# Start-up and tail of the raw Bass mixture-of-experts kernel: first up-projection order, split of weight slice 1, last F-slice in column halves

A Trainium2 kernel in raw Bass, reviewed for correctness before it was run.

## The reference

~~~python
import numpy as np
import jax
import jax.numpy as jnp
def _softmax(x, axis=-1):
    return jax.nn.softmax(x, axis=axis)
def _gelu(x):
    return jax.nn.gelu(x, approximate=True)
def _silu(x):
    return jax.nn.silu(x)
def _sigmoid(x):
    return jax.nn.sigmoid(x)
def _layernorm(x, axis=-1, eps=1e-05):
    m = jnp.mean(x, axis=axis, keepdims=True)
    v = jnp.var(x, axis=axis, keepdims=True)
    return (x - m) / jnp.sqrt(v + eps)
def _scatter_add(tgt, idx, src, axis=0):
    return tgt.at[idx].add(src)
def _segment_sum(src, seg, n):
    return jax.ops.segment_sum(src, seg, n)
kernel_name = 'mk_cond_resid_d1_seqx_r4_d18104'
def setup_inputs(seed: int=0):
    np.random.seed(seed)
    _w = jnp.asarray
    def _rec_inputs():
        import jax
        import jax.numpy as jnp
        _rk = jax.random.key(seed)
        x = -0.0005207 + 1.001 * jax.random.normal(jax.random.fold_in(_rk, 1), (64, 64, 256), jnp.float32)
        _lenS = 64 - jax.random.randint(jax.random.fold_in(_rk, 7), (64,), 0, max(1, 64 // 4) + 1, jnp.int32)
        _lenS2 = 64 - jax.random.randint(jax.random.fold_in(_rk, 8), (64,), 0, max(1, 64 // 4) + 1, jnp.int32)
        fside_Bx8_0 = jax.random.uniform(jax.random.fold_in(_rk, 11), (64, 8), jnp.float32, 0.0, 0.556406)
        condB_sharedgateprob = jax.random.uniform(jax.random.fold_in(_rk, 12), (64,), jnp.float32, 0.0, 0.794948)
        return (x, fside_Bx8_0, condB_sharedgateprob)
    x, fside_Bx8_0, condB_sharedgateprob = _rec_inputs()
    def _L0_cond_setup():
        import jax, jax.numpy as jnp
        import numpy as np
        E, B, S, D, F = (8, 2, 256, 256, 1024)
        key = jax.random.key(seed)
        ks = jax.random.split(key, 9)
        sc_d = 1.0 / np.sqrt(D)
        sc_f = 1.0 / np.sqrt(F)
        hidden_states = jax.random.normal(ks[0], (B, S, D), dtype=jnp.float32)
        gating_probs = jax.nn.softmax(jax.random.normal(ks[1], (B, E), dtype=jnp.float32), axis=-1)
        shared_gate_prob = jax.nn.sigmoid(jax.random.normal(ks[2], (B, 1), dtype=jnp.float32))
        Wg = jax.random.normal(ks[3], (E, D, F), dtype=jnp.float32) * sc_d
        Wu = jax.random.normal(ks[4], (E, D, F), dtype=jnp.float32) * sc_d
        Wd = jax.random.normal(ks[5], (E, F, D), dtype=jnp.float32) * sc_f
        Sg = jax.random.normal(ks[6], (D, F), dtype=jnp.float32) * sc_d
        Su = jax.random.normal(ks[7], (D, F), dtype=jnp.float32) * sc_d
        Sd = jax.random.normal(ks[8], (F, D), dtype=jnp.float32) * sc_f
        return {'hidden_states': hidden_states, 'gating_probs': gating_probs, 'shared_gate_prob': shared_gate_prob, 'Wg': Wg, 'Wu': Wu, 'Wd': Wd, 'Sg': Sg, 'Su': Su, 'Sd': Sd}
    _L0_cond_all = _L0_cond_setup()
    _L0_cond_in = {k: v for k, v in _L0_cond_all.items() if k in ('Wg', 'Wu', 'Wd', 'Sg', 'Su', 'Sd')}
    del _L0_cond_all
    return {'x': x, 'fside_Bx8_0': fside_Bx8_0, 'condB_sharedgateprob': condB_sharedgateprob, 'L0_cond_Wg': _L0_cond_in['Wg'], 'L0_cond_Wu': _L0_cond_in['Wu'], 'L0_cond_Wd': _L0_cond_in['Wd'], 'L0_cond_Sg': _L0_cond_in['Sg'], 'L0_cond_Su': _L0_cond_in['Su'], 'L0_cond_Sd': _L0_cond_in['Sd']}
def reference(x, fside_Bx8_0, condB_sharedgateprob, L0_cond_Wg, L0_cond_Wu, L0_cond_Wd, L0_cond_Sg, L0_cond_Su, L0_cond_Sd):
    import jax
    import jax.numpy as jnp
    def _L0_cond_ref(hidden_states, gating_probs, shared_gate_prob, Wg, Wu, Wd, Sg, Su, Sd):
        import jax, jax.numpy as jnp
        import numpy as np
        E, B, S, D, F = (8, 2, 256, 256, 1024)
        h = hidden_states
        g = jnp.einsum('bsd,edf->ebsf', h, Wg)
        u = jnp.einsum('bsd,edf->ebsf', h, Wu)
        expert_outs = jnp.einsum('ebsf,efd->ebsd', jax.nn.silu(g) * u, Wd)
        expert_output = jnp.einsum('be,ebsd->bsd', gating_probs, expert_outs)
        shared = jnp.einsum('bsf,fd->bsd', jax.nn.silu(h @ Sg) * (h @ Su), Sd)
        sg = shared_gate_prob[:, :, None]
        return (1.0 - sg) * expert_output + sg * shared
    x = x + _L0_cond_ref(x, fside_Bx8_0, condB_sharedgateprob[:, None], L0_cond_Wg, L0_cond_Wu, L0_cond_Wd, L0_cond_Sg, L0_cond_Su, L0_cond_Sd)
    return x
_drawn_inputs = setup_inputs
def setup_inputs(seed=0):
    import zlib
    import numpy as np
    out = dict(_drawn_inputs(seed))
    spreads = {}
    factors = {}
    for name, (base, spread) in spreads.items():
        noise = np.random.default_rng([zlib.crc32(name.encode()), seed]).standard_normal(out[name].shape)
        drawn = base * np.exp(spread * noise) if base else spread * noise
        out[name] = jnp.asarray(drawn.astype(out[name].dtype))
    for name, factor in factors.items():
        out[name] = (out[name] * factor).astype(out[name].dtype)
    return out
~~~

## The kernel before

This version passed the check below.

~~~python
from contextlib import ExitStack
import concourse.bass as bass
from concourse import mybir
F32 = mybir.dt.float32
F32R = mybir.dt.float32r
ALU = mybir.AluOpType
ACT = mybir.ActivationFunctionType
P = 128
TB = 512
WARM = 7
def not_first(b):
    return not (isinstance(b, int) and b == 0)
def moe_program(nc, x_dram, gating_dram, shared_dram, w_dram, out_dram):
    NT, _, K, _ = x_dram.shape
    NE, NF, _, SLICE = w_dram.shape
    BATCH = shared_dram.shape[0]
    SEQ = NT * TB // BATCH
    BPB = TB // SEQ
    NB = NE * NT
    D = K * P
    with ExitStack() as ctx:
        def sb(name, shape, dt=F32):
            return ctx.enter_context(nc.sbuf_tensor(name, shape, dt))
        def sem(name):
            return ctx.enter_context(nc.semaphore(name))
        out_acc = sb("out_acc", [P, NT * K * TB])
        x_hi = sb("x_hi", [P, NT * K * TB], F32R)
        x_lo = sb("x_lo", [P, NT * K * TB], F32R)
        w_stage = sb("w_stage", [P, NF, SLICE])
        w_hi = sb("w_hi", [P, NF, SLICE], F32R)
        w_lo = sb("w_lo", [P, NF, SLICE], F32R)
        h = sb("h", [P, 2, TB])
        h_hi = sb("h_hi", [P, 2, TB], F32R)
        h_lo = sb("h_lo", [P, 2, TB], F32R)
        scaled = sb("scaled", [P, K * TB])
        zero = sb("zero", [P, 1])
        silu_of_zero = sb("silu_of_zero", [P, 1])
        warm = sb("warm", [P, TB], F32R)
        gates = sb("gates", [P, BATCH, NE - 1])
        coef = sb("coef", [P, NE * BATCH])
        one_minus = sb("one_minus", [P, BATCH])
        g_ps = ctx.enter_context(nc.psum_tensor("g_ps", [P, 2, TB], F32))
        u_ps = ctx.enter_context(nc.psum_tensor("u_ps", [P, 2, TB], F32))
        down_ps = ctx.enter_context(nc.psum_tensor("down_ps", [P, K, TB], F32))
        x0_landed = [sem(f"x0_landed{k}") for k in range(K)]
        w0_gate_landed = sem("w0_gate_landed")
        w0_rest_landed = sem("w0_rest_landed")
        x_landed = [sem(f"x_landed{t}") for t in range(1, NT)]
        w_landed = [sem(f"w_landed{s}") for s in range(NF)]
        gates_landed = sem("gates_landed")
        gates_step = sem("gates_step")
        coef_ready = sem("coef_ready")
        zero_set = sem("zero_set")
        warm_set = sem("warm_set")
        x0_hi_done = sem("x0_hi_done")
        x0_ready = sem("x0_ready")
        w0_gate_hi_done = sem("w0_gate_hi_done")
        w0_gate_ready = sem("w0_gate_ready")
        w0_rest_hi_done = sem("w0_rest_hi_done")
        x_hi_done = sem("x_hi_done")
        x_ready = sem("x_ready")
        w_hi_done = sem("w_hi_done")
        w_ready = sem("w_ready")
        g_done = sem("g_done")
        u_done = sem("u_done")
        silu_done = sem("silu_done")
        h_done = sem("h_done")
        h_hi_done = sem("h_hi_done")
        h_lo_done = sem("h_lo_done")
        down_done = sem("down_done")
        scaled_done = sem("scaled_done")
        acc_done = sem("acc_done")
        last_down = sem("last_down")
        last_scaled = sem("last_scaled")
        last_acc = sem("last_acc")
        stored = sem("stored")
        block = ctx.enter_context(nc.Block())
        XB = K * TB
        GATE = K * P
        @block.sync
        def _(sp):
            def load_x(t):
                sp.dma_start(out_acc[:, t * XB:(t + 1) * XB],
                             x_dram[t].rearrange("p k n -> p (k n)")).then_inc(x_landed[t - 1], 16)
            sp.dma_start(w_stage[:, 0, :GATE], w_dram[0, 0][:, :GATE]).then_inc(w0_gate_landed, 16)
            sp.dma_start(out_acc[:, TB:XB], x_dram[0][:, 1:].rearrange("p k n -> p (k n)")).then_inc(x0_landed[1], 16)
            for s in range(1, NF):
                sp.dma_start(w_stage[:, s, :], w_dram[0, s]).then_inc(w_landed[s], 16)
            sp.dma_start(gates[:].rearrange("p b e -> p (b e)"),
                         gating_dram.rearrange("b e -> (b e)").partition_broadcast(P)).then_inc(gates_landed, 16)
            sp.dma_start(coef[:, (NE - 1) * BATCH:], shared_dram.partition_broadcast(P)).then_inc(gates_landed, 16)
            for t in range(1, NT):
                load_x(t)
            with sp.Fori(1, NE) as e:
                for s in range(NF):
                    sp.wait_ge(w_ready, (e - 1) * NF + (s + 1))
                    sp.dma_start(w_stage[:, s, :],
                                 w_dram[bass.ds(e, 1), s].rearrange("a p n -> (a p) n")).then_inc(w_landed[s], 16)
            for t in range(NT - 1):
                sp.wait_ge(acc_done, NB - NT + t + 1)
                sp.dma_start(out_dram[t].rearrange("p k n -> p (k n)"),
                             out_acc[:, t * XB:(t + 1) * XB]).then_inc(stored, 16)
            for d in range(K):
                sp.wait_ge(last_acc, d + 1)
                c = (NT - 1) * XB + d * TB
                sp.dma_start(out_dram[NT - 1][:, d], out_acc[:, c:c + TB]).then_inc(stored, 16)
            sp.wait_ge(stored, 16 * (NT - 1 + K))
        @block.gpsimd
        def _(pool):
            def split_x(t):
                c = slice(t * XB, (t + 1) * XB)
                pool.wait_ge(x_landed[t - 1], 16)
                nc.gpsimd.tensor_copy(x_hi[:, c], out_acc[:, c]).then_inc(x_hi_done, 1)
                pool.wait_ge(x_hi_done, t)
                nc.gpsimd.tensor_tensor(x_lo[:, c], out_acc[:, c], x_hi[:, c].bitcast(F32),
                                        ALU.subtract).then_inc(x_ready, 1)
            def split_slice(s, done):
                nc.gpsimd.tensor_tensor(w_hi[:, s, :], w_stage[:, s, :], zero[:, 0:1].to_broadcast([P, SLICE]),
                                        ALU.subtract).then_inc(w_hi_done, 1)
                pool.wait_ge(w_hi_done, done + 1)
                nc.gpsimd.tensor_tensor(w_lo[:, s, :], w_stage[:, s, :], w_hi[:, s, :].bitcast(F32),
                                        ALU.subtract).then_inc(w_ready, 1)
            nc.gpsimd.memset(zero[:], 0.0).then_inc(zero_set, 1)
            for s in range(1, NF):
                pool.wait_ge(w_landed[s], 16)
                nc.gpsimd.tensor_copy(w_hi[:, s, :], w_stage[:, s, :]).then_inc(w_hi_done, 1)
            pool.wait_ge(x_ready, 1)
            for t in range(1, NT):
                split_x(t)
            pool.wait_ge(zero_set, 1)
            with pool.Fori(1, NE) as e:
                for s in range(NF):
                    pool.wait_ge(w_landed[s], e * 16 + (16 if s else 0))
                    pool.wait_ge(down_done, e * (NT * NF) + (s + 1 - NF))
                    split_slice(s, e * NF + (s - 1))
        @block.tensor
        def _(pe):
            def product(out, weight, hi, lo, first, last):
                nc.tensor.matmul(out, weight[0], hi, start=first, stop=False)
                nc.tensor.matmul(out, weight[0], lo, start=False, stop=False)
                return nc.tensor.matmul(out, weight[1], hi, start=False, stop=last)
            def tile(s, c):
                return w_hi[:, s, c * P:(c + 1) * P], w_lo[:, s, c * P:(c + 1) * P]
            def up_product(ps, s, c0, k, t):
                x = bass.ds(t * XB + k * TB, TB)
                return product(ps[:, s % 2, :], tile(s, c0 + k), x_hi[:, x], x_lo[:, x], k == 0, k == K - 1)
            def up(s, b, t):
                pe.wait_ge(w_ready, (b // NT) * NF + (s + 1))
                if s == 0:
                    pe.wait_ge(x_ready, t + 1)
                for ps, read, done, c0 in ((g_ps, silu_done, g_done, 0), (u_ps, h_done, u_done, K)):
                    if s >= 2 or not_first(b):
                        pe.wait_ge(read, b * NF + (s - 1))
                    for k in range(K):
                        last = up_product(ps, s, c0, k, t)
                    last.then_inc(done, 1)
            def first_up():
                pe.wait_ge(w0_gate_ready, 1)
                for k in range(K):
                    if k < K - 1:
                        pe.wait_ge(x0_ready, k + 1)
                    else:
                        pe.wait_ge(x_ready, 1)
                    last = up_product(g_ps, 0, 0, k, 0)
                last.then_inc(g_done, 1)
                pe.wait_ge(w_ready, 1)
                for k in range(K):
                    last = up_product(u_ps, 0, K, k, 0)
                last.then_inc(u_done, 1)
            def down(s, b, parts=False):
                pe.wait_ge(h_lo_done, b * NF + (s + 1))
                if s == 0 and not_first(b):
                    pe.wait_ge(scaled_done, b)
                for d in range(K):
                    last = product(down_ps[:, d, :], tile(s, 2 * K + d), h_hi[:, s % 2, :], h_lo[:, s % 2, :],
                                   s == 0, s == NF - 1)
                    if parts:
                        last.then_inc(last_down, 1)
                if not parts:
                    last.then_inc(down_done, 1)
            def rest(b, t):
                for s in range(1, NF):
                    up(s, b, t)
                    down(s - 1, b)
            def block_of(b):
                rest(b, b % NT)
                up(0, b + 1, (b + 1) % NT)
                down(NF - 1, b)
            pe.wait_ge(warm_set, 1)
            for _ in range(WARM):
                nc.tensor.matmul(down_ps[:, 0, :], warm[:, :P], warm[:], start=True, stop=True)
            first_up()
            block_of(0)
            with pe.Fori(1, NB - 1) as b:
                block_of(b)
            rest(NB - 1, NT - 1)
            down(NF - 1, NB - 1, parts=True)
        @block.scalar
        def _(act):
            def step(s, b):
                early = s < 2 and not not_first(b)
                act.wait_ge(g_done, b * NF + (s + 1))
                if not early:
                    act.wait_ge(h_lo_done, b * NF + (s - 1))
                nc.scalar.activation(h[:, s % 2, :], g_ps[:, s % 2, :], ACT.Silu).then_inc(silu_done, 1)
                act.wait_ge(h_done, b * NF + (s + 1))
                if not early:
                    act.wait_ge(down_done, b * NF + (s - 1))
                nc.scalar.copy(h_hi[:, s % 2, :], h[:, s % 2, :]).then_inc(h_hi_done, 1)
            def rest(b):
                for s in range(1, NF):
                    step(s, b)
            act.dma_start(out_acc[:, :TB], x_dram[0][:, 0]).then_inc(x0_landed[0], 16)
            act.dma_start(w_stage[:, 0, GATE:], w_dram[0, 0][:, GATE:]).then_inc(w0_rest_landed, 16)
            act.wait_ge(warm_set, 1)
            nc.scalar.activation(silu_of_zero[:], warm[:, 0:1].bitcast(F32), ACT.Silu)
            for k in range(K):
                act.wait_ge(x0_landed[k], 16)
                nc.scalar.copy(x_hi[:, k * TB:(k + 1) * TB], out_acc[:, k * TB:(k + 1) * TB]).then_inc(x0_hi_done, 1)
            act.wait_ge(w0_rest_landed, 16)
            nc.scalar.copy(w_hi[:, 0, GATE:], w_stage[:, 0, GATE:]).then_inc(w0_rest_hi_done, 1)
            step(0, 0)
            rest(0)
            with act.Fori(1, NB) as b:
                step(0, b)
                rest(b)
        @block.vector
        def _(dve):
            def step(s, b):
                dve.wait_ge(u_done, b * NF + (s + 1))
                dve.wait_ge(silu_done, b * NF + (s + 1))
                nc.vector.tensor_tensor(h[:, s % 2, :], u_ps[:, s % 2, :], h[:, s % 2, :],
                                        ALU.mult).then_inc(h_done, 1)
                dve.wait_ge(h_hi_done, b * NF + (s + 1))
                nc.vector.tensor_tensor(h_lo[:, s % 2, :], h[:, s % 2, :], h_hi[:, s % 2, :].bitcast(F32),
                                        ALU.subtract).then_inc(h_lo_done, 1)
            def finish(b, t):
                dve.wait_ge(down_done, b * NF + NF)
                c = coef[:, bass.ds(b * BPB, BPB)]
                c = bass.AP(c.tensor, c.offset, [c.ap[0], [0, K], c.ap[1], [0, SEQ]])
                split = "p (k b n) -> p k b n"
                nc.vector.tensor_tensor(scaled[:].rearrange(split, k=K, b=BPB),
                                        down_ps[:].rearrange("p k (b n) -> p k b n", b=BPB), c,
                                        ALU.mult).then_inc(scaled_done, 1)
                acc = out_acc[:, bass.ds(t * XB, XB)]
                dve.wait_ge(scaled_done, b + 1)
                nc.vector.tensor_tensor(acc, acc, scaled[:], ALU.add).then_inc(acc_done, 1)
            def lo(dst, whole, hi, done):
                nc.vector.tensor_tensor(dst, whole, hi.bitcast(F32), ALU.subtract).then_inc(done, 1)
            def slice_lo(s):
                dve.wait_ge(w_hi_done, s)
                lo(w_lo[:, s, :], w_stage[:, s, :], w_hi[:, s, :], w_ready)
            def coefficients():
                dve.wait_ge(gates_landed, 32)
                shared = coef[:, (NE - 1) * BATCH:]
                nc.vector.tensor_scalar(one_minus[:], shared, -1.0, 1.0, ALU.mult, ALU.add).then_inc(gates_step, 1)
                dve.wait_ge(gates_step, 1)
                for e in range(NE - 1):
                    last = nc.vector.tensor_tensor(coef[:, e * BATCH:(e + 1) * BATCH], gates[:, :, e], one_minus[:],
                                                   ALU.mult)
                last.then_inc(coef_ready, 1)
            nc.vector.memset(warm[:].bitcast(F32), 0.0).then_inc(warm_set, 1)
            dve.wait_ge(w0_gate_landed, 16)
            nc.vector.tensor_copy(w_hi[:, 0, :GATE], w_stage[:, 0, :GATE]).then_inc(w0_gate_hi_done, 1)
            dve.wait_ge(w0_gate_hi_done, 1)
            lo(w_lo[:, 0, :GATE], w_stage[:, 0, :GATE], w_hi[:, 0, :GATE], w0_gate_ready)
            for k in range(K):
                dve.wait_ge(x0_hi_done, k + 1)
                c = slice(k * TB, (k + 1) * TB)
                lo(x_lo[:, c], out_acc[:, c], x_hi[:, c], x0_ready if k < K - 1 else x_ready)
            dve.wait_ge(w0_rest_hi_done, 1)
            lo(w_lo[:, 0, GATE:], w_stage[:, 0, GATE:], w_hi[:, 0, GATE:], w_ready)
            for s in range(NF):
                if s + 1 < NF:
                    slice_lo(s + 1)
                step(s, 0)
            coefficients()
            step(0, 1)
            dve.wait_ge(coef_ready, 1)
            finish(0, 0)
            with dve.Fori(1, NB - 1) as b:
                for s in range(1, NF):
                    step(s, b)
                step(0, b + 1)
                finish(b, b % NT)
            for s in range(1, NF):
                step(s, NB - 1)
            for d in range(K):
                dve.wait_ge(last_down, d + 1)
                part = scaled[:, d * TB:(d + 1) * TB]
                c = coef[:, (NB - 1) * BPB:]
                c = bass.AP(c.tensor, c.offset, [c.ap[0], c.ap[1], [0, SEQ]])
                split = "p (b n) -> p b n"
                nc.vector.tensor_tensor(part.rearrange(split, b=BPB), down_ps[:, d, :].rearrange(split, b=BPB), c,
                                        ALU.mult).then_inc(last_scaled, 1)
                acc = out_acc[:, (NT - 1) * XB + d * TB:(NT - 1) * XB + (d + 1) * TB]
                dve.wait_ge(last_scaled, d + 1)
                nc.vector.tensor_tensor(acc, acc, part, ALU.add).then_inc(last_acc, 1)
def kernel(x, fside_Bx8_0, condB_sharedgateprob, L0_cond_Wg, L0_cond_Wu, L0_cond_Wd, L0_cond_Sg, L0_cond_Su,
           L0_cond_Sd):
    import numpy as np
    import concourse.bacc as bacc
    from concourse.bass_utils import run_bass_kernel_spmd
    x, gating, shared, wg, wu, wd, sg, su, sd = (np.asarray(a) for a in (
        x, fside_Bx8_0, condB_sharedgateprob, L0_cond_Wg, L0_cond_Wu, L0_cond_Wd, L0_cond_Sg, L0_cond_Su,
        L0_cond_Sd))
    D, F = sg.shape
    K, NF, NE = D // P, F // P, wg.shape[0] + 1
    NT = x.size // D // TB
    xt = np.ascontiguousarray(x.reshape(NT, TB, K, P).transpose(0, 3, 2, 1))
    def columns(w, s):
        w = np.concatenate([w, s[None]]).reshape(NE, K, P, NF, P)
        return w.transpose(0, 3, 2, 1, 4)
    down = np.concatenate([wd, sd[None]]).reshape(NE, NF, P, K, P)
    w = np.concatenate([columns(wg, sg), columns(wu, su), down], axis=3)
    w = np.ascontiguousarray(w.reshape(NE, NF, P, 3 * K * P))
    nc = bacc.Bacc("TRN2", target_bir_lowering=False, num_devices=1)
    arrays = {"x_t": xt, "gating": np.ascontiguousarray(gating), "shared": np.ascontiguousarray(shared), "w": w}
    aps = [nc.dram_tensor(n, a.shape, F32, kind="ExternalInput").ap() for n, a in arrays.items()]
    out = nc.dram_tensor("out", xt.shape, F32, kind="ExternalOutput").ap()
    moe_program(nc, *aps, out)
    r = run_bass_kernel_spmd(nc, [arrays], core_ids=[0])
    got = r.results[0]["out"]
    return got.transpose(0, 3, 2, 1).reshape(x.shape)
~~~

## The change

The change shortens the two ends of the kernel. At the start, ScalarE takes over the high part of weight slice 1, and the first gate and up products begin on high parts before the low parts are ready. At the end, the last F-slice of the last block is cut into two 256-column halves, so that multiply, split, down product, scaling, accumulation and store form a pipeline across engines. Two more warm-up matmuls cover the initial load.

~~~diff
--- before.py
+++ after.py
@@ -6,9 +6,9 @@
 ALU = mybir.AluOpType
 ACT = mybir.ActivationFunctionType
 P = 128
 TB = 512
-WARM = 7
+WARM = 9
 def not_first(b):
     return not (isinstance(b, int) and b == 0)
 def moe_program(nc, x_dram, gating_dram, shared_dram, w_dram, out_dram):
     NT, _, K, _ = x_dram.shape
@@ -56,8 +56,9 @@
         x0_ready = sem("x0_ready")
         w0_gate_hi_done = sem("w0_gate_hi_done")
         w0_gate_ready = sem("w0_gate_ready")
         w0_rest_hi_done = sem("w0_rest_hi_done")
+        w1_hi_done = sem("w1_hi_done")
         x_hi_done = sem("x_hi_done")
         x_ready = sem("x_ready")
         w_hi_done = sem("w_hi_done")
         w_ready = sem("w_ready")
@@ -69,15 +70,19 @@
         h_lo_done = sem("h_lo_done")
         down_done = sem("down_done")
         scaled_done = sem("scaled_done")
         acc_done = sem("acc_done")
+        last_h = sem("last_h")
+        last_h_hi = sem("last_h_hi")
+        last_h_lo = sem("last_h_lo")
         last_down = sem("last_down")
         last_scaled = sem("last_scaled")
         last_acc = sem("last_acc")
         stored = sem("stored")
         block = ctx.enter_context(nc.Block())
         XB = K * TB
         GATE = K * P
+        HALVES = [slice(0, TB // 2), slice(TB // 2, TB)]
         @block.sync
         def _(sp):
             def load_x(t):
                 sp.dma_start(out_acc[:, t * XB:(t + 1) * XB],
@@ -99,13 +104,13 @@
             for t in range(NT - 1):
                 sp.wait_ge(acc_done, NB - NT + t + 1)
                 sp.dma_start(out_dram[t].rearrange("p k n -> p (k n)"),
                              out_acc[:, t * XB:(t + 1) * XB]).then_inc(stored, 16)
-            for d in range(K):
-                sp.wait_ge(last_acc, d + 1)
-                c = (NT - 1) * XB + d * TB
-                sp.dma_start(out_dram[NT - 1][:, d], out_acc[:, c:c + TB]).then_inc(stored, 16)
-            sp.wait_ge(stored, 16 * (NT - 1 + K))
+            last_block = out_acc[:, (NT - 1) * XB:].rearrange("p (k n) -> p k n", k=K)
+            for half, c in enumerate(HALVES):
+                sp.wait_ge(last_acc, half + 1)
+                sp.dma_start(out_dram[NT - 1][:, :, c], last_block[:, :, c]).then_inc(stored, 16)
+            sp.wait_ge(stored, 16 * (NT - 1 + len(HALVES)))
         @block.gpsimd
         def _(pool):
             def split_x(t):
                 c = slice(t * XB, (t + 1) * XB)
@@ -120,9 +125,9 @@
                 pool.wait_ge(w_hi_done, done + 1)
                 nc.gpsimd.tensor_tensor(w_lo[:, s, :], w_stage[:, s, :], w_hi[:, s, :].bitcast(F32),
                                         ALU.subtract).then_inc(w_ready, 1)
             nc.gpsimd.memset(zero[:], 0.0).then_inc(zero_set, 1)
-            for s in range(1, NF):
+            for s in range(2, NF):
                 pool.wait_ge(w_landed[s], 16)
                 nc.gpsimd.tensor_copy(w_hi[:, s, :], w_stage[:, s, :]).then_inc(w_hi_done, 1)
             pool.wait_ge(x_ready, 1)
             for t in range(1, NT):
@@ -131,54 +136,67 @@
             with pool.Fori(1, NE) as e:
                 for s in range(NF):
                     pool.wait_ge(w_landed[s], e * 16 + (16 if s else 0))
                     pool.wait_ge(down_done, e * (NT * NF) + (s + 1 - NF))
-                    split_slice(s, e * NF + (s - 1))
+                    split_slice(s, e * NF + (s - 2))
         @block.tensor
         def _(pe):
             def product(out, weight, hi, lo, first, last):
                 nc.tensor.matmul(out, weight[0], hi, start=first, stop=False)
                 nc.tensor.matmul(out, weight[0], lo, start=False, stop=False)
                 return nc.tensor.matmul(out, weight[1], hi, start=False, stop=last)
             def tile(s, c):
                 return w_hi[:, s, c * P:(c + 1) * P], w_lo[:, s, c * P:(c + 1) * P]
-            def up_product(ps, s, c0, k, t):
-                x = bass.ds(t * XB + k * TB, TB)
-                return product(ps[:, s % 2, :], tile(s, c0 + k), x_hi[:, x], x_lo[:, x], k == 0, k == K - 1)
             def up(s, b, t):
                 pe.wait_ge(w_ready, (b // NT) * NF + (s + 1))
                 if s == 0:
                     pe.wait_ge(x_ready, t + 1)
                 for ps, read, done, c0 in ((g_ps, silu_done, g_done, 0), (u_ps, h_done, u_done, K)):
                     if s >= 2 or not_first(b):
                         pe.wait_ge(read, b * NF + (s - 1))
                     for k in range(K):
-                        last = up_product(ps, s, c0, k, t)
+                        x = bass.ds(t * XB + k * TB, TB)
+                        last = product(ps[:, s % 2, :], tile(s, c0 + k), x_hi[:, x], x_lo[:, x], k == 0, k == K - 1)
                     last.then_inc(done, 1)
             def first_up():
+                x = [slice(k * TB, (k + 1) * TB) for k in range(K)]
                 pe.wait_ge(w0_gate_ready, 1)
+                for k in range(K):
+                    pe.wait_ge(x0_hi_done, k + 1)
+                    nc.tensor.matmul(g_ps[:, 0, :], tile(0, k)[0], x_hi[:, x[k]], start=(k == 0), stop=False)
+                    nc.tensor.matmul(g_ps[:, 0, :], tile(0, k)[1], x_hi[:, x[k]], start=False, stop=False)
                 for k in range(K):
                     if k < K - 1:
                         pe.wait_ge(x0_ready, k + 1)
                     else:
                         pe.wait_ge(x_ready, 1)
-                    last = up_product(g_ps, 0, 0, k, 0)
+                    last = nc.tensor.matmul(g_ps[:, 0, :], tile(0, k)[0], x_lo[:, x[k]], start=False, stop=(k == K - 1))
                 last.then_inc(g_done, 1)
+                pe.wait_ge(w0_rest_hi_done, 1)
+                for k in range(K):
+                    nc.tensor.matmul(u_ps[:, 0, :], tile(0, K + k)[0], x_hi[:, x[k]], start=(k == 0), stop=False)
+                    nc.tensor.matmul(u_ps[:, 0, :], tile(0, K + k)[0], x_lo[:, x[k]], start=False, stop=False)
                 pe.wait_ge(w_ready, 1)
                 for k in range(K):
-                    last = up_product(u_ps, 0, K, k, 0)
+                    last = nc.tensor.matmul(u_ps[:, 0, :], tile(0, K + k)[1], x_hi[:, x[k]], start=False,
+                                            stop=(k == K - 1))
                 last.then_inc(u_done, 1)
-            def down(s, b, parts=False):
+            def down(s, b):
                 pe.wait_ge(h_lo_done, b * NF + (s + 1))
                 if s == 0 and not_first(b):
                     pe.wait_ge(scaled_done, b)
                 for d in range(K):
                     last = product(down_ps[:, d, :], tile(s, 2 * K + d), h_hi[:, s % 2, :], h_lo[:, s % 2, :],
                                    s == 0, s == NF - 1)
-                    if parts:
-                        last.then_inc(last_down, 1)
-                if not parts:
-                    last.then_inc(down_done, 1)
+                last.then_inc(down_done, 1)
+            def last_step_down():
+                s = NF - 1
+                for half, c in enumerate(HALVES):
+                    pe.wait_ge(last_h_lo, half + 1)
+                    for d in range(K):
+                        last = product(down_ps[:, d, c], tile(s, 2 * K + d), h_hi[:, s % 2, c], h_lo[:, s % 2, c],
+                                       False, half == len(HALVES) - 1)
+                    last.then_inc(last_down, 1)
             def rest(b, t):
                 for s in range(1, NF):
                     up(s, b, t)
                     down(s - 1, b)
@@ -193,9 +211,9 @@
             block_of(0)
             with pe.Fori(1, NB - 1) as b:
                 block_of(b)
             rest(NB - 1, NT - 1)
-            down(NF - 1, NB - 1, parts=True)
+            last_step_down()
         @block.scalar
         def _(act):
             def step(s, b):
                 early = s < 2 and not not_first(b)
@@ -218,13 +236,25 @@
                 act.wait_ge(x0_landed[k], 16)
                 nc.scalar.copy(x_hi[:, k * TB:(k + 1) * TB], out_acc[:, k * TB:(k + 1) * TB]).then_inc(x0_hi_done, 1)
             act.wait_ge(w0_rest_landed, 16)
             nc.scalar.copy(w_hi[:, 0, GATE:], w_stage[:, 0, GATE:]).then_inc(w0_rest_hi_done, 1)
+            act.wait_ge(w_landed[1], 16)
+            nc.scalar.copy(w_hi[:, 1, :], w_stage[:, 1, :]).then_inc(w1_hi_done, 1)
             step(0, 0)
             rest(0)
-            with act.Fori(1, NB) as b:
+            with act.Fori(1, NB - 1) as b:
                 step(0, b)
                 rest(b)
+            for s in range(NF - 1):
+                step(s, NB - 1)
+            s = NF - 1
+            act.wait_ge(g_done, NB * NF)
+            act.wait_ge(h_lo_done, NB * NF - 2)
+            nc.scalar.activation(h[:, s % 2, :], g_ps[:, s % 2, :], ACT.Silu).then_inc(silu_done, 1)
+            act.wait_ge(down_done, NB * NF - 2)
+            for half, c in enumerate(HALVES):
+                act.wait_ge(last_h, half + 1)
+                nc.scalar.copy(h_hi[:, s % 2, c], h[:, s % 2, c]).then_inc(last_h_hi, 1)
         @block.vector
         def _(dve):
             def step(s, b):
                 dve.wait_ge(u_done, b * NF + (s + 1))
@@ -247,9 +277,12 @@
                 nc.vector.tensor_tensor(acc, acc, scaled[:], ALU.add).then_inc(acc_done, 1)
             def lo(dst, whole, hi, done):
                 nc.vector.tensor_tensor(dst, whole, hi.bitcast(F32), ALU.subtract).then_inc(done, 1)
             def slice_lo(s):
-                dve.wait_ge(w_hi_done, s)
+                if s == 1:
+                    dve.wait_ge(w1_hi_done, 1)
+                else:
+                    dve.wait_ge(w_hi_done, s - 1)
                 lo(w_lo[:, s, :], w_stage[:, s, :], w_hi[:, s, :], w_ready)
             def coefficients():
                 dve.wait_ge(gates_landed, 32)
                 shared = coef[:, (NE - 1) * BATCH:]
@@ -282,21 +315,32 @@
                 for s in range(1, NF):
                     step(s, b)
                 step(0, b + 1)
                 finish(b, b % NT)
-            for s in range(1, NF):
+            for s in range(1, NF - 1):
                 step(s, NB - 1)
-            for d in range(K):
-                dve.wait_ge(last_down, d + 1)
-                part = scaled[:, d * TB:(d + 1) * TB]
-                c = coef[:, (NB - 1) * BPB:]
-                c = bass.AP(c.tensor, c.offset, [c.ap[0], c.ap[1], [0, SEQ]])
-                split = "p (b n) -> p b n"
-                nc.vector.tensor_tensor(part.rearrange(split, b=BPB), down_ps[:, d, :].rearrange(split, b=BPB), c,
-                                        ALU.mult).then_inc(last_scaled, 1)
-                acc = out_acc[:, (NT - 1) * XB + d * TB:(NT - 1) * XB + (d + 1) * TB]
-                dve.wait_ge(last_scaled, d + 1)
-                nc.vector.tensor_tensor(acc, acc, part, ALU.add).then_inc(last_acc, 1)
+            s = NF - 1
+            dve.wait_ge(u_done, NB * NF)
+            dve.wait_ge(silu_done, NB * NF)
+            for c in HALVES:
+                nc.vector.tensor_tensor(h[:, s % 2, c], u_ps[:, s % 2, c], h[:, s % 2, c], ALU.mult).then_inc(last_h, 1)
+            for half, c in enumerate(HALVES):
+                dve.wait_ge(last_h_hi, half + 1)
+                lo(h_lo[:, s % 2, c], h[:, s % 2, c], h_hi[:, s % 2, c], last_h_lo)
+            scaled_block = scaled[:].rearrange("p (k n) -> p k n", k=K)
+            acc_block = out_acc[:, (NT - 1) * XB:].rearrange("p (k n) -> p k n", k=K)
+            for half, c in enumerate(HALVES):
+                dve.wait_ge(last_down, half + 1)
+                rows = BPB // len(HALVES)
+                co = coef[:, (NB - 1) * BPB + half * rows:(NB - 1) * BPB + (half + 1) * rows]
+                co = bass.AP(co.tensor, co.offset, [co.ap[0], [0, K], co.ap[1], [0, SEQ]])
+                split = "p k (b n) -> p k b n"
+                nc.vector.tensor_tensor(scaled_block[:, :, c].rearrange(split, b=rows),
+                                        down_ps[:, :, c].rearrange(split, b=rows), co, ALU.mult).then_inc(last_scaled, 1)
+            for half, c in enumerate(HALVES):
+                dve.wait_ge(last_scaled, half + 1)
+                acc = acc_block[:, :, c]
+                nc.vector.tensor_tensor(acc, acc, scaled_block[:, :, c], ALU.add).then_inc(last_acc, 1)
 def kernel(x, fside_Bx8_0, condB_sharedgateprob, L0_cond_Wg, L0_cond_Wu, L0_cond_Wd, L0_cond_Sg, L0_cond_Su,
            L0_cond_Sd):
     import numpy as np
     import concourse.bacc as bacc
~~~

## The check

The check is the build for the chip, then a run in the instruction-level simulator with its race detector on. The run must end, and the outputs must be finite and agree with the reference within bounds. The ways it can end:

A. it passes
B. a data race: two accesses to the same memory (SBUF, PSUM or DRAM) that nothing orders, a PSUM bank conflict among them
C. a semaphore race: a wait that different increments can meet, or an increment or clear that is not ordered with a wait and can change what the wait sees
D. deadlock or hang: instructions wait on each other for ever, whether the build finds the cycle, the simulator stops, or the run times out
E. NaN or inf turns up in an output or on the way
F. wrong values: finite, but they differ from the reference by more than the check allows
G. a read of memory that was never written or still holds another tile's data, or an access out of bounds
H. the build refuses the kernel: no space, an operand or instruction that the hardware rules do not allow, or a check of the builder such as low-precision accumulation
I. the chip stops the program with an error

## The review, before the run

Sizes: K=2, NT=8, NF=8, NE=9, NB=72, BPB=8, SEQ=64, XB=1024. `g_ps`, `u_ps` and `down_ps` each hold two banks, one per 512-column row.

**Tail, PSUM (the riskiest place).** `last_step_down` computes columns 0–255 of `down_ps[:, 0]` and `down_ps[:, 1]`, raises `last_down` to 1, then computes columns 256–511 of the same two rows. A row of 512 fp32 is exactly one bank, so both halves share both banks.

VectorE passes `dve.wait_ge(last_down, half + 1)` at 1 and reads `down_ps[:, :, c]` for half 0. TensorE's half 1 waits only for `pe.wait_ge(last_h_lo, half + 1)`, that is 2. VectorE raised that before it reached the `last_down` wait. Nothing makes the half-1 matmuls wait for the half-0 read, and nothing makes that read wait for them.

They also overlap in time. The second `h_lo` half is one 256-column VectorE operation behind the first, while TensorE needs six 256-column matmuls for half 0. Half 1 is therefore normally ready to issue just as the read starts.

The bytes are disjoint but the bank and quadrants are the same. The Trainium skill's page "PSUM — Partial Sum Buffer" says such a pair collides even at disjoint columns and must be guarded by bank and quadrant. The earlier tail split by `d`, so TensorE wrote bank 1 while VectorE read bank 0.

**Tail, accumulation flags.** `start=False` is right, because `down(0, 71)` opened the group over all 512 columns. Only half 1 carries `stop`, so half 0 is read from an open group. The hardware allows that when the read is synchronised.

**Tail, SBUF.**
- `h[:, 1]` is overwritten after `h_lo_done` ≥ 574, which is step (5, 71). This is safe.
- `h_hi[:, 1]` is rewritten after `down_done` ≥ 574, when `down(5, 71)` is done. VectorE's `h_lo` writes inherit this through `last_h_hi`.
- VectorE's read of its own `h` goes through `last_h` → ScalarE → `last_h_hi`.
- TensorE's read of `h_hi` is ordered through `last_h_hi` → VectorE → `last_h_lo`.
- `scaled` is read after `last_scaled` reaches half+1, and each store follows `last_acc`.

**Counts.**
- `stored` reaches 16·(7+2)=144 and the wait is for 144.
- `acc_done` ends at 71, which is the largest value waited for.
- `g_done`, `u_done` and `silu_done` reach 576. `h_done` and `h_lo_done` end at 575, and no wait asks for more than 574 or 575.
- ScalarE's loop covers blocks 1–70, then steps 0–6 of block 71, then the special step.

**Slice 1 on ScalarE.** The order is `w_landed[1]` → copy → `w1_hi_done` → `slice_lo(1)` → `w_ready` 2. The reload of `w_stage[:, 1]` waits for `w_ready` ≥ 2, so both readers are finished. GpSimd now makes six initial increments of `w_hi_done`. `slice_lo(s)` waits for s−1, and `split_slice` at e=1, s=0 waits for 7. These agree. No wait cycle appears, since the first loads are issued unconditionally.

**First up product.** `x0_hi_done` covers `x_hi`, `w0_gate_ready` covers both gate parts, and `w0_rest_hi_done` covers `w_hi[:, 0, GATE:]`. `w_ready` 1 covers its low part. Each bank gets one `start` and the same six products as before, reordered.

**Shapes and numerics.** `co` takes columns 568–571 and 572–575 of the 576 in `coef`. The `[P, 2, 4, 64]` patterns have the same rank as those in `finish`. The output slices match `last_block[:, :, c]`. All three split products remain, so precision is unchanged.

Least trust: the half-0 read of `down_ps` beside the half-1 matmuls. The remaining doubt is whether the detector judges by bank or only by bytes.

A 0.20, B 0.72, C 0.02, D 0.01, E 0.01, F 0.01, G 0.01, H 0.01, I 0.01

Forecast: B

## The result

The version failed with a data race.

~~~text
PsumBankConflict: PSUM bank conflict (core 0): DVE READ(down_ps) and the earlier PE WRITE(down_ps) both use PSUM bank 4, partitions 0-31, and nothing orders them: the earlier instruction is PE instruction #10380 and engine DVE is only synchronized with PE instructions through #10377. Two engines may not access one 2048-byte PSUM bank within the same 32-partition quadrant at the same time, reads included and whether or not their bytes overlap (here partitions 0-127 on PE and 0-127 on DVE): the bank is one single-ported RAM per partition and the hardware does not arbitrate. On trn2 the NEFF runs to completion and NRT reports TRAINIUM_NC_ERROR_TYPE_PSUM_COLLISION (NRT_EXEC_COMPLETED_WITH_ERR, code 1004), a colliding read can return corrupted data and a colliding Activation or DVE write is mostly dropped; measured for every pairing of a PE write, an Activation read or write and a DVE read or write in one block, clean across quadrants and across banks. Order the two with a semaphore wait, or put them on different banks. (neuron-cc's scheduler fences such pairs, in a pass concourse does not run; Tile serializes the accesses to each PSUM bank.)
Prior Instruction I-934 :  PE Matmult out=[dt.float32@down_ps_set+256:[[1024, 128], [1, 256]]] in=[dt.float32r@h_hi_set+768:[[1024, 128], [1, 256]], dt.float32r@w_lo_set+5888:[[6144, 128], [1, 128]]] start_tensor_calc=False stop_tensor_calc=True tile_size=(128, 128) tile_position=(0, 0) 
Current Instruction I-1333 : DVE TensorTensor wait:S[last_down]>=1 out=[dt.float32@scaled_set:[[1024, 128], [512, 2], [1, 256]]] in=[dt.float32@down_ps_set:[[1024, 128], [512, 2], [1, 256]], dt.float32@coef_set+568:[[576, 128], [0, 2], [1, 4], [0, 64]]] op=AluOpType.mult  update:S[last_scaled]++1
~~~

## The repair

A later version passed the same check. Against the failing version:

~~~diff
--- before.py
+++ after.py
@@ -105,11 +105,11 @@
                 sp.wait_ge(acc_done, NB - NT + t + 1)
                 sp.dma_start(out_dram[t].rearrange("p k n -> p (k n)"),
                              out_acc[:, t * XB:(t + 1) * XB]).then_inc(stored, 16)
-            last_block = out_acc[:, (NT - 1) * XB:].rearrange("p (k n) -> p k n", k=K)
-            for half, c in enumerate(HALVES):
-                sp.wait_ge(last_acc, half + 1)
-                sp.dma_start(out_dram[NT - 1][:, :, c], last_block[:, :, c]).then_inc(stored, 16)
-            sp.wait_ge(stored, 16 * (NT - 1 + len(HALVES)))
+            for d in range(K):
+                sp.wait_ge(last_acc, d + 1)
+                c = (NT - 1) * XB + d * TB
+                sp.dma_start(out_dram[NT - 1][:, d], out_acc[:, c:c + TB]).then_inc(stored, 16)
+            sp.wait_ge(stored, 16 * (NT - 1 + K))
         @block.gpsimd
         def _(pool):
             def split_x(t):
@@ -195,7 +195,8 @@
                     for d in range(K):
                         last = product(down_ps[:, d, c], tile(s, 2 * K + d), h_hi[:, s % 2, c], h_lo[:, s % 2, c],
                                        False, half == len(HALVES) - 1)
-                    last.then_inc(last_down, 1)
+                        if half == len(HALVES) - 1:
+                            last.then_inc(last_down, 1)
             def rest(b, t):
                 for s in range(1, NF):
                     up(s, b, t)
@@ -326,20 +327,18 @@
             for half, c in enumerate(HALVES):
                 dve.wait_ge(last_h_hi, half + 1)
                 lo(h_lo[:, s % 2, c], h[:, s % 2, c], h_hi[:, s % 2, c], last_h_lo)
-            scaled_block = scaled[:].rearrange("p (k n) -> p k n", k=K)
-            acc_block = out_acc[:, (NT - 1) * XB:].rearrange("p (k n) -> p k n", k=K)
-            for half, c in enumerate(HALVES):
-                dve.wait_ge(last_down, half + 1)
-                rows = BPB // len(HALVES)
-                co = coef[:, (NB - 1) * BPB + half * rows:(NB - 1) * BPB + (half + 1) * rows]
-                co = bass.AP(co.tensor, co.offset, [co.ap[0], [0, K], co.ap[1], [0, SEQ]])
-                split = "p k (b n) -> p k b n"
-                nc.vector.tensor_tensor(scaled_block[:, :, c].rearrange(split, b=rows),
-                                        down_ps[:, :, c].rearrange(split, b=rows), co, ALU.mult).then_inc(last_scaled, 1)
-            for half, c in enumerate(HALVES):
-                dve.wait_ge(last_scaled, half + 1)
-                acc = acc_block[:, :, c]
-                nc.vector.tensor_tensor(acc, acc, scaled_block[:, :, c], ALU.add).then_inc(last_acc, 1)
+            parts = [scaled[:, d * TB:(d + 1) * TB] for d in range(K)]
+            for d in range(K):
+                dve.wait_ge(last_down, d + 1)
+                c = coef[:, (NB - 1) * BPB:]
+                c = bass.AP(c.tensor, c.offset, [c.ap[0], c.ap[1], [0, SEQ]])
+                split = "p (b n) -> p b n"
+                nc.vector.tensor_tensor(parts[d].rearrange(split, b=BPB), down_ps[:, d, :].rearrange(split, b=BPB), c,
+                                        ALU.mult).then_inc(last_scaled, 1)
+            for d in range(K):
+                dve.wait_ge(last_scaled, d + 1)
+                acc = out_acc[:, (NT - 1) * XB + d * TB:(NT - 1) * XB + (d + 1) * TB]
+                nc.vector.tensor_tensor(acc, acc, parts[d], ALU.add).then_inc(last_acc, 1)
 def kernel(x, fside_Bx8_0, condB_sharedgateprob, L0_cond_Wg, L0_cond_Wu, L0_cond_Wd, L0_cond_Sg, L0_cond_Su,
            L0_cond_Sd):
     import numpy as np
~~~

## Which parts matter

Each of these was run through the same check:

- only the part of the repair at lines 108 to 112 (from `last_block = out_acc[:, (NT - 1) * XB:].rearrange("p (k n) -> p k n", `) of the failing version: failed with a data race, as before
- only the part of the repair at lines 198 to 198 (from `last.then_inc(last_down, 1)`) of the failing version: failed with a data race, as before
- only the part of the repair at lines 329 to 342 (from `scaled_block = scaled[:].rearrange("p (k n) -> p k n", k=K)`) of the failing version: failed with a data race, as before
- the repair without its part at lines 108 to 112 (from `last_block = out_acc[:, (NT - 1) * XB:].rearrange("p (k n) -> p k n", `) of the failing version: failed with a data race ("RaceCondition: Single-core race (core 0) / READ(out_acc) without proper synchronization with prior op WRITE(out_acc) which is DVE instruction #1322, but this READ is only synchronized with DVE instructions through #1321. The current op is SDMA packets on HWDGE queue of SP (qSPDynamicHW) engines 0,1,2,3,4,5,6,7,8,9,10,11,12,13,14,15 (#89 on engine 0). / Prior Instruction I-1339 : DVE TensorTensor wait:S[last_scaled]>=2 out=[dt.float32@out_acc_set+7680:[[8192, 128], [1, 512]]] in=[dt.float32@out_acc_set+7680:[[8192, 128], [1, 512]], dt.float32@scaled_set+5")
- the repair without its part at lines 198 to 198 (from `last.then_inc(last_down, 1)`) of the failing version: failed with a data race, as before
- the repair without its part at lines 329 to 342 (from `scaled_block = scaled[:].rearrange("p (k n) -> p k n", k=K)`) of the failing version: failed with a data race, as before

## Why

**The fault.** It lies between TensorE's `last_step_down` and VectorE's scaling loop near the end. `last_step_down` cuts the last down product by columns. For each `c` in `HALVES` it runs `product(down_ps[:, d, c], ...)` for both `d`, then `last.then_inc(last_down, 1)`. VectorE then does `dve.wait_ge(last_down, half + 1)` and reads `down_ps[:, :, c]`.

A row of `down_ps` is 512 fp32, which is one 2 KiB bank. `g_ps` and `u_ps` are allocated first with two rows each, so `down_ps[:, 0]` is bank 4, the bank in the message. Both column halves of that row share it.

**The order of events.**
- `last_down` ≥ 1 shows only that half 0 is finished.
- TensorE may then start half 1 after `pe.wait_ge(last_h_lo, 2)`. VectorE supplies that count before it reaches its `last_down` wait.
- No line makes the half-1 writes wait for the half-0 read, and none makes the read wait for them.

**The instruction numbers.** There are 9 warm-up matmuls. Blocks and steps give 576 up steps of 12 matmuls and 575 ordinary down steps of 6. The sum is 9 + 6912 + 3450 = 10371.
- Half 0 adds six matmuls, ending at 10377. That is the number through which the message says VectorE is synchronized.
- Half 1 starts with `d = 0`, and its third product is 10380, the write in the message.
- The operands agree. The output is `down_ps_set+256`, and `w_lo_set+5888` is 7·768 + 4·128, slice 7 and tile 4, so `d = 0`.
- The reader, I-1333, waits for `S[last_down]>=1` and reads columns 0–255 of both rows.

The bytes do not overlap. The bank and quadrants do, and the checker judges by those.

**The repair.** TensorE still computes in column halves, but raises `last_down` only in the last half, once per `d`. VectorE now reads one whole row `down_ps[:, d, :]` per count.
- When the count is 1, both halves of row 0 are written. TensorE has only bank 5 left, while VectorE reads bank 4.
- When the count is 2, TensorE has finished.

This is a real cure: every write of the last down product to a bank is now ordered before VectorE's read of that bank. The price is that VectorE no longer scales half 0 while half 1 is being computed.

**What the runs of parts decide.** The TensorE part (line 198) and the VectorE part (lines 329–342) must go in together. Each alone fails with a data race, and so does the repair without either one.
- Without the TensorE part, count 1 still means half 0, yet VectorE would read all of row 0.
- Without the VectorE part, count 1 comes before row 1's second half, yet VectorE would read both rows.

Those two readings come from the code. The runs say only "failed with a data race, as before" and show neither bank nor instruction.

The SyncE part (lines 108–112) does not touch the PSUM fault. It is needed because `last_acc` now counts rows, while the old stores take a column half of both rows. Without it, the run reports a different race: a store reads `out_acc` ordered only through DVE #1321, against the write by #1322.

**Not involved.** `WARM`, the slice-1 split on ScalarE, the reordered `first_up`, and the halved multiply, `h_hi` and `h_lo` work are unchanged in the passing version.

**Not settled.** The message reports missing order. It does not say how many cycles the two instructions overlapped. A smaller change, making both VectorE reads wait for `last_down` ≥ 2, should also order them (not run).

## On a chip

Yes, if the accesses overlap in time, which nothing in the kernel prevents. The Trainium skill's page "PSUM — Partial Sum Buffer" reports that a TensorE write and a VectorE read in one bank and quadrant, disjoint columns included, raise `PSUM_COLLISION` with status 1004, and that the reader mostly gets wrong data. This kernel's tail was not run on a chip.

## The review in hindsight

The review was right in letter and in cause. The deciding step was turning the tile shape into banks: "A row of 512 fp32 is exactly one bank, so both halves share both banks." It then looked for an edge in each direction between the half-0 read and the half-1 matmuls and found none, noting that `last_h_lo` reaches 2 before VectorE gets to its `last_down` wait.

The comparison with the old tail also pointed at the cure, since splitting by `d` had kept TensorE and VectorE on different banks. The repair returns to that split for the reads.

The doubt it left open, "whether the detector judges by bank or only by bytes", is answered by the message: "whether or not their bytes overlap". Its statement that the two "also overlap in time" is an estimate that no run shows, and the verdict does not need it. The passing version keeps the changed start-up code and, apart from the stores, `last_down`, `last_scaled` and `last_acc`, the code behind the other counts, and nothing in the runs contradicts the review there. The rewritten stores still total 144.

## What to carry to other kernels

When a pipeline stage that goes through PSUM is cut into finer pieces, work out which bank each piece falls in before trusting the semaphores. Pieces with disjoint columns of one bank and the same quadrants still need an order between a TensorE write and another engine's read. Check that the signal follows the last write to the bank it hands over, and that any later write to that bank waits for the read. When the meaning of a count changes from column half to row, every waiter further down must be checked against the new meaning, as the store race without the SyncE part shows.
